# Decoder layer: self-attention, cross-attention and ternary gated feed-forward

A Trainium2 kernel in raw Bass, and a series of changes to it. Each change is traced through the code, then its result is given.

The kernel runs a setup block, a projection block and then one attention block each for self-attention and cross-attention, the last of which also holds the ternary feed-forward. The projection works on eight groups of four batches through `over_groups`, while attention works on 32 batches through `over_units`, a software pipeline with peeled first units, a hardware loop and drain units. PE does the matmuls and transposes, ACT the exponentials and many PSUM copies, DVE the maxima, normalisation and residuals, Pool many of the low-part subtractions and SP most of the DMAs. Two-deep SBUF buffers and eight shared PSUM banks carry the data. Inside a block the engines are ordered by explicit semaphore counts, which the loops compute from the group or unit index.

## The inputs

The reference program's inputs, by name, type and shape:

~~~text
x: float32 [32, 128, 256]
ctx_1024: float32 [32, 128, 256]
fside_BxSxS2_0: float32 [32, 128, 128]
mask_BxS2_ff1: float32 [32, 128]
L0_attn_Wq: float32 [256, 256]
L0_attn_Wk: float32 [256, 256]
L0_attn_Wv: float32 [256, 256]
L0_attn_Wo: float32 [256, 256]
L0_xattn_Wq: float32 [256, 256]
L0_xattn_bq: float32 [256]
L0_xattn_Wk: float32 [256, 256]
L0_xattn_bk: float32 [256]
L0_xattn_Wv: float32 [256, 256]
L0_xattn_bv: float32 [256]
L0_xattn_Wo: float32 [256, 256]
L0_xattn_bo: float32 [256]
L0_ffn_w_gate: float32 [1024, 256]
L0_ffn_w_up: float32 [1024, 256]
L0_ffn_w_down: float32 [256, 1024]
~~~

## The kernel

This version passes the check below. Parts that the changes do not touch are left out, as marked.

~~~python
from contextlib import ExitStack
import numpy as np
import concourse.bass as bass
from concourse import mybir
F32 = mybir.dt.float32
F32R = mybir.dt.float32r
F16 = mybir.dt.float16
BF16 = mybir.dt.bfloat16
ALU = mybir.AluOpType
ACT = mybir.ActivationFunctionType
AXX = mybir.AxisListType.X
P = 128
B, T, D = 32, 128, 256
H, DH = 16, 16
KT = D // P
INNER = 1024
IT = INNER // P
HG = 4
NG = H // HG
VW = DH + 1
SLOTS = 4
PART_OF_SLOT = {"q": (0, 0, 1, 1), "k": (0, 1, 0, 1)}
EPS = 1e-5
SCALE = DH ** -0.5
NEG = -1e30
MAGIC = 1.5 * 2.0 ** 23
QMAX = 127.0
GB = 4
NGRP = B // GB
LOOP_FIRST, LOOP_LAST = 1, B // 4 - 1
class Unit:
    def __init__(self, i, u):
        self.i, self.u = i, u
    def n(self, k=0, times=1):
        return self.i * (4 * times) + (self.u + k) * times
    def half(self, k, times):
        return self.i * (2 * times) + (self.u + k) // 2 * times
    def par(self, k=0):
        return (self.u + k) % 2
    def pair_par(self, k=0):
        return (self.u + k) // 2 % 2
    def has(self, k):
        return not isinstance(self.i, int) or 0 <= 4 * self.i + self.u + k < B
def over_units(eng, unit, drain):
    for u in range(4 * LOOP_FIRST):
        unit(Unit(u // 4, u % 4))
    with eng.Fori(LOOP_FIRST, LOOP_LAST) as i:
        for u in range(4):
            unit(Unit(i, u))
    for n in range(4 * LOOP_LAST, B + drain):
        unit(Unit(n // 4, n % 4))
def wait(eng, sem, value):
    if not isinstance(value, int) or value > 0:
        eng.wait_ge(sem, value)
def link(eng, ins, sem, value):
    ins.then_inc(sem, 1)
    eng.wait_ge(sem, value)
class Memory:
    pass
# ... lines 60 to 63 left out
def setup_block(nc, m, a):
    with ExitStack() as ctx:
        def sb(name, shape, dt):
            return ctx.enter_context(nc.sbuf_tensor(name, shape, dt))
        def sem(name):
            return ctx.enter_context(nc.semaphore(name))
# ... lines 70 to 94 left out
        def _(sp):
            for n in ("gate", "up", "down"):
                sp.dma_start(raw[n][:, :].rearrange("p (k n) -> p k n", n=a[n].shape[1]),
                             a[n].rearrange("(k p) n -> p k n", p=P)).then_inc(ffn_loaded, 16)
        @block.scalar
        def _(act):
            for dst, src in loads:
                act.dma_start(dst, src).then_inc(loaded, 16)
            act.wait_ge(loaded, 16 * len(loads))
            nc.scalar.copy(m.ident[:, :], consts[:, 0:P]).then_inc(act_step, 1)
            nc.scalar.copy(m.ident_bf[:, :], consts[:, 0:P]).then_inc(act_step, 1)
            nc.scalar.copy(m.causal[:, :, :], consts[:, P:3 * P].rearrange("p (s t) -> p s t", s=2)).then_inc(act_step, 1)
            nc.scalar.copy(m.head_rows[:, :, :], sel_raw[:, :].rearrange("p (h t) -> p h t", t=P)).then_inc(act_step, 1)
            act.wait_ge(act_step, 4)
        @block.gpsimd
        def _(pool):
            nc.gpsimd.memset(ones[:, :], 1.0).then_inc(ones_set, 1)
            nc.gpsimd.memset(m.minus_half[:, :], -0.5).then_inc(ones_set, 1)
            nc.gpsimd.memset(m.eps_col[:, :], EPS).then_inc(ones_set, 1)
            pool.wait_ge(ones_set, 3)
        @block.tensor
        def _(pe):
            pe.wait_ge(ones_set, 1)
            pe.wait_ge(sizes_done, 3)
            nc.tensor.matmul(m.bank[0][:, 0:3], ones[:, :], sizes[:, :], start=True, stop=True).then_inc(sums_done, 1)
        @block.vector
        def _(dve):
            dve.wait_ge(ffn_loaded, 48)
            for j, n in enumerate(("gate", "up", "down")):
                nc.vector.tensor_reduce(sizes[:, j:j + 1], raw[n][:, :], AXX, ALU.add,
                                        apply_absolute_value=True).then_inc(sizes_done, 1)
            dve.wait_ge(sums_done, 1)
            link(dve, nc.vector.tensor_scalar(m.mean_size[:, :], m.bank[0][:, 0:3], 1.0 / (INNER * D), 1e-5,
                                              ALU.mult, ALU.max), step, 1)
            link(dve, nc.vector.reciprocal(inv[:, :], m.mean_size[:, :]), step, 2)
            for j, n in enumerate(("gate", "up", "down")):
                r = raw[n][:, :]
                link(dve, nc.vector.tensor_scalar(r, r, inv[:, j:j + 1], MAGIC, ALU.mult, ALU.add), step, 3 + 3 * j)
                link(dve, nc.vector.tensor_scalar(r, r, MAGIC, 1.0, ALU.subtract, ALU.min), step, 4 + 3 * j)
                link(dve, nc.vector.tensor_scalar(m.ternary[n][:, :, :].rearrange("p k n -> p (k n)"), r, -1.0, None,
                                                  ALU.max), step, 5 + 3 * j)
            link(dve, nc.vector.tensor_scalar(m.gate_col[:, :], m.mean_size[:, 0:1], 0.5 / QMAX, None, ALU.mult), step, 12)
            link(dve, nc.vector.scalar_tensor_tensor(out=m.prod_col[:, :], in0=m.gate_col[:, :], scalar=1.0 / QMAX,
                                                in1=m.mean_size[:, 1:2], op0=ALU.mult, op1=ALU.mult), step, 13)
            link(dve, nc.vector.tensor_scalar(m.down_col[:, :], m.mean_size[:, 2:3], 1.0 / QMAX, None, ALU.mult), step, 14)
            dve.wait_ge(loaded, 16 * len(loads))
            link(dve, nc.vector.tensor_scalar(m.key_neg[:, :], m.key_neg[:, :], 0.0, NEG, ALU.is_equal, ALU.mult), step, 15)
            link(dve, nc.vector.tensor_scalar(m.key_col[:, :], m.key_col[:, :], 0.0, NEG, ALU.is_equal, ALU.mult), step, 16)
            link(dve, nc.vector.tensor_scalar(m.nan_col[:, :], m.nan_col[:, :], 0.0, 3e38, ALU.is_equal, ALU.mult), step, 17)
            link(dve, nc.vector.tensor_scalar(m.nan_col[:, :], m.nan_col[:, :], 3e38, 0.0, ALU.mult, ALU.mult), step, 18)
            for j in range(2):
                for v in (m.v_self, m.v_cross):
                    nc.vector.memset(v[j][:, :, :, 1, DH], 0.0)
                    nc.vector.memset(v[j][:, :, :, 0, DH], 1.0)
            nc.vector.memset(inv[:, 0:1], 0.0).then_inc(step, 1)
            dve.wait_ge(step, 19)
def projection_block(nc, m, a):
    with ExitStack() as ctx:
        def sb(name, shape, dt):
            return ctx.enter_context(nc.sbuf_tensor(name, shape, dt))
        def sem(name):
            return ctx.enter_context(nc.semaphore(name))
        TOK = GB * T
# ... lines 158 to 165 left out
        ve = sb("ve", [P, GB], F32)
        rstd = sb("rstd", [P, GB], F32)
        x_in = [sem(f"x_in{j}") for j in range(2)]
        c_in = [sem(f"c_in{j}") for j in range(2)]
        stored = [sem(f"stored{j}") for j in range(2)]
        ln_step, ve_ready, rs_ready, h_ready = sem("ln_step"), sem("ve_ready"), sem("rs_ready"), sem("h_ready")
        t_ps, ht_ready = sem("t_ps"), sem("ht_ready")
        q_ps, k_ps, v_ps, k2_ps, v2_ps = sem("q_ps"), sem("k_ps"), sem("v_ps"), sem("k2_ps"), sem("v2_ps")
        q_hi, q_lo, k_hi, k_lo = sem("q_hi"), sem("q_lo"), sem("k_hi"), sem("k_lo")
        v_hi, v_lo = sem("v_hi"), sem("v_lo")
        k2_full, k2_hi, k2_lo = sem("k2_full"), sem("k2_hi"), sem("k2_lo")
        v2_full, v2_hi, v2_lo = sem("v2_full"), sem("v2_hi"), sem("v2_lo")
        block = ctx.enter_context(nc.Block())
        STORES = 8 * 16
        def over_groups(eng, unit):
            with eng.Fori(0, NGRP // 2 - 1) as i:
                for v in range(2):
                    unit(i, v, True)
            unit(NGRP // 2 - 1, 0, True)
            unit(NGRP // 2 - 1, 1, False)
        @block.sync
        def _(sp):
            def load(i, v):
                j = i * 2 + v
                sp.dma_start(m.x[:, bass.ts(j, GB), :], a["x"][bass.ts(j, GB)].rearrange("b t d -> t b d")).then_inc(x_in[v], 16)
                sp.dma_start(ctx_t[v][:, :, :], a["ctx_t"][:, bass.ts(j, TOK)].rearrange("(k p) t -> p k t", p=P)).then_inc(c_in[v], 16)
            def store(i, v):
                j = i * 2 + v
                sp.wait_ge(q_lo, j * 2 + 2)
                sp.wait_ge(k2_lo, j * 2 + 2)
                sp.wait_ge(k_lo, j * 2 + 2)
                for n in ("q1", "k1", "k2"):
                    for s in range(2):
                        sp.dma_start(m.scratch[n][s, :, bass.ts(j, TOK)].rearrange("(k p) t -> p k t", p=P),
                                     part[n][v][:, s, :, :]).then_inc(stored[v], 16)
                sp.wait_ge(v_lo, j * 2 + 2)
                sp.wait_ge(v2_lo, j * 2 + 2)
                for n, t in (("v1", m.v_self), ("v2", m.v_cross)):
                    sp.dma_start(m.scratch[n][bass.ts(j, GB)].rearrange("b t f -> t b f"),
                                 t[v][:, :, :, :, :].rearrange("p b h s d -> p b (h s d)")).then_inc(stored[v], 16)
            load(0, 0)
            load(0, 1)
            with sp.Fori(0, NGRP // 2 - 1) as i:
                for v in range(2):
                    sp.wait_ge(k2_ps, i * 4 + 2 * v + 2)
                    load(i + 1, v)
                    store(i, v)
            for v in range(2):
                store(NGRP // 2 - 1, v)
            for v in range(2):
                sp.wait_ge(stored[v], STORES * NGRP // 2)
        @block.tensor
        def _(pe):
            def turn(i, v):
                j = i * 2 + v
                pe.wait_ge(h_ready, j + 1)
                wait(pe, ht_ready, j * 2)
                for k in range(KT):
                    for b in range(GB):
                        last = nc.tensor.transpose(m.bank[6 + k][:, b * T:(b + 1) * T],
                                                   h[v][:, b, k * P:(k + 1) * P], m.ident[:, :])
                    last.then_inc(t_ps, 1)
            def width_major(w, rhs, banks, done):
                for mt in range(KT):
                    for k in range(KT):
                        last = nc.tensor.matmul(m.bank[banks + mt][:, :], m.wt[w][:, k, mt * P:(mt + 1) * P],
                                                rhs[:, k, :], start=(k == 0), stop=(k == KT - 1))
                    last.then_inc(done, 1)
            def token_major(w, lhs, banks, done):
                for b in range(GB):
                    for k in range(KT):
                        last = nc.tensor.matmul(m.bank[banks + b // 2][:, b % 2 * D:(b % 2 + 1) * D],
                                                lhs[:, k, b * T:(b + 1) * T], m.wt[w][:, k, :],
                                                start=(k == 0), stop=(k == KT - 1))
                    if b % 2:
                        last.then_inc(done, 1)
            def unit(i, v, more):
                j = i * 2 + v
                pe.wait_ge(ht_ready, j * 2 + 2)
                wait(pe, k_lo, j * 2)
                width_major("wq1", h_t[v], 0, q_ps)
                pe.wait_ge(c_in[v], i * 16 + 16)
                wait(pe, v2_full, j * 2)
                width_major("wk2", ctx_t[v], 2, k2_ps)
                pe.wait_ge(q_lo, j * 2 + 2)
                width_major("wk1", h_t[v], 0, k_ps)
                wait(pe, v_lo, j * 2)
                token_major("wv1", h_t[v], 4, v_ps)
                if more:
                    turn(i + (v + 1) // 2, (v + 1) % 2)
                pe.wait_ge(k2_full, j * 2 + 2)
                token_major("wv2", k_full, 2, v2_ps)
            turn(0, 0)
            over_groups(pe, unit)
        @block.scalar
        def _(act):
            def turned(i, v):
                j = i * 2 + v
                for k in range(KT):
                    act.wait_ge(t_ps, j * 2 + k + 1)
                    nc.scalar.copy(h_t[v][:, k, :], m.bank[6 + k][:, :]).then_inc(ht_ready, 1)
            def unit(i, v, more):
                j = i * 2 + v
                wait(act, stored[v], i * STORES)
                for mt in range(KT):
                    act.wait_ge(q_ps, j * 2 + mt + 1)
                    nc.scalar.mul(part["q1"][v][:, 0, mt, :], m.bank[mt][:, :], SCALE).then_inc(q_hi, 1)
                wait(act, k2_lo, j * 2)
                for mt in range(KT):
                    act.wait_ge(k2_ps, j * 2 + mt + 1)
                    nc.scalar.activation(k_full[:, mt, :], m.bank[2 + mt][:, :], ACT.Identity,
                                         bias=m.bias_k[:, mt:mt + 1]).then_inc(k2_full, 1)
                for mt in range(KT):
                    act.wait_ge(k_ps, j * 2 + mt + 1)
                    nc.scalar.copy(part["k1"][v][:, 0, mt, :], m.bank[mt][:, :]).then_inc(k_hi, 1)
                for c in range(2):
                    act.wait_ge(v_ps, j * 2 + c + 1)
                    nc.scalar.copy(m.v_self[v][:, 2 * c:2 * c + 2, :, 0, 0:DH],
                                   m.bank[4 + c][:, :].rearrange("p (b h d) -> p b h d", h=H, d=DH)).then_inc(v_hi, 1)
                if more:
                    turned(i + (v + 1) // 2, (v + 1) % 2)
                for c in range(2):
                    act.wait_ge(v2_full, j * 2 + c + 1)
                    nc.scalar.copy(m.v_cross[v][:, 2 * c:2 * c + 2, :, 0, 0:DH],
                                   v_full[:, 2 * c:2 * c + 2, :].rearrange("p b (h d) -> p b h d", d=DH)).then_inc(v2_hi, 1)
            turned(0, 0)
            over_groups(act, unit)
        @block.vector
        def _(dve):
            def row_stats(i, v):
                j = i * 2 + v
                for b in range(GB):
                    ins = nc.vector.bn_stats(stats[:, b, :], m.x[:, j * GB + b, :])
                link(dve, ins, ln_step, j * 2 + 1)
                wait(dve, h_ready, j)
            def norm(i, v):
                j = i * 2 + v
                for b in range(GB):
                    ins = nc.vector.bn_aggr(mv[:, b, :], stats[:, b, :])
                link(dve, ins, ln_step, j * 2 + 2)
                nc.vector.tensor_scalar(ve[:, :], mv[:, :, 1], EPS, None, ALU.add).then_inc(ve_ready, 1)
                dve.wait_ge(rs_ready, j + 1)
                wait(dve, t_ps, j * 2)
                for b in range(GB):
                    ins = nc.vector.tensor_scalar(h[v][:, b, :], m.x[:, j * GB + b, :], mv[:, b, 0:1],
                                                  rstd[:, b:b + 1], ALU.subtract, ALU.mult)
                ins.then_inc(h_ready, 1)
            def unit(i, v, more):
                j = i * 2 + v
                for mt in range(KT):
                    dve.wait_ge(q_hi, j * 2 + mt + 1)
                    nc.vector.scalar_tensor_tensor(out=part["q1"][v][:, 1, mt, :], in0=m.bank[mt][:, :], scalar=SCALE,
                                                   in1=part["q1"][v][:, 0, mt, :], op0=ALU.mult,
                                                   op1=ALU.subtract).then_inc(q_lo, 1)
                for mt in range(KT):
                    dve.wait_ge(k2_full, j * 2 + mt + 1)
                    nc.vector.tensor_copy(part["k2"][v][:, 0, mt, :], k_full[:, mt, :]).then_inc(k2_hi, 1)
                if more:
                    dve.wait_ge(x_in[(v + 1) % 2], (i + (v + 1) // 2) * 16 + 16)
                for mt in range(KT):
                    dve.wait_ge(k_hi, j * 2 + mt + 1)
                    nc.vector.tensor_tensor(part["k1"][v][:, 1, mt, :], m.bank[mt][:, :], part["k1"][v][:, 0, mt, :],
                                            ALU.subtract).then_inc(k_lo, 1)
                if more:
                    row_stats(i + (v + 1) // 2, (v + 1) % 2)
                for c in range(2):
                    dve.wait_ge(v_hi, j * 2 + c + 1)
                    nc.vector.tensor_tensor(m.v_self[v][:, 2 * c:2 * c + 2, :, 1, 0:DH],
                                            m.bank[4 + c][:, :].rearrange("p (b h d) -> p b h d", h=H, d=DH),
                                            m.v_self[v][:, 2 * c:2 * c + 2, :, 0, 0:DH], ALU.subtract).then_inc(v_lo, 1)
                if more:
                    norm(i + (v + 1) // 2, (v + 1) % 2)
                for c in range(2):
                    dve.wait_ge(v2_ps, j * 2 + c + 1)
                    wait(dve, v2_lo, j * 2)
                    nc.vector.tensor_tensor(v_full[:, 2 * c:2 * c + 2, :],
                                            m.bank[2 + c][:, :].rearrange("p (b d) -> p b d", d=D),
                                            m.bias_v[:, :].unsqueeze(1).to_broadcast([P, 2, D]),
                                            ALU.add).then_inc(v2_full, 1)
            dve.wait_ge(x_in[0], 16)
            row_stats(0, 0)
            norm(0, 0)
            over_groups(dve, unit)
        @block.gpsimd
        def _(pool):
            def rsqrt(i, v):
                j = i * 2 + v
                pool.wait_ge(ve_ready, j + 1)
                nc.gpsimd.tensor_tensor(rstd[:, :], ve[:, :], m.minus_half[:, :], ALU.pow).then_inc(rs_ready, 1)
            def unit(i, v, more):
                j = i * 2 + v
                for mt in range(KT):
                    pool.wait_ge(k2_hi, j * 2 + mt + 1)
                    nc.gpsimd.tensor_tensor(part["k2"][v][:, 1, mt, :], k_full[:, mt, :], part["k2"][v][:, 0, mt, :],
                                            ALU.subtract).then_inc(k2_lo, 1)
                if more:
                    rsqrt(i + (v + 1) // 2, (v + 1) % 2)
                for c in range(2):
                    pool.wait_ge(v2_hi, j * 2 + c + 1)
                    nc.gpsimd.tensor_tensor(m.v_cross[v][:, 2 * c:2 * c + 2, :, 1, 0:DH],
                                            v_full[:, 2 * c:2 * c + 2, :].rearrange("p b (h d) -> p b h d", d=DH),
                                            m.v_cross[v][:, 2 * c:2 * c + 2, :, 0, 0:DH], ALU.subtract).then_inc(v2_lo, 1)
            rsqrt(0, 0)
            over_groups(pool, unit)
def attention_block(nc, m, a, cross):
    tag = "x" if cross else "s"
    qn, kn, vn, wo = ("q2", "k2", "v2", "wo2") if cross else ("q1", "k1", "v1", "wo1")
    DRAIN = 3
    with ExitStack() as ctx:
        def sb(name, shape, dt):
            return ctx.enter_context(nc.sbuf_tensor(f"{tag}_{name}", shape, dt))
        def sem(name):
            return ctx.enter_context(nc.semaphore(f"{tag}_{name}"))
# ... lines 379 to 447 left out
        def _(sp):
            def load_stacks(pair, par):
                for name, dst in ((qn, qs[par]), (kn, ks[par])):
                    for s, part in enumerate(PART_OF_SLOT[name[0]]):
                        sp.dma_start(dst[s * DH:(s + 1) * DH, :, :],
                                     m.scratch[name][part, :, bass.ts(pair, 2 * T)].rearrange("(h d) t -> d h t", d=DH)
                                     ).then_inc(stack_in[par], 16)
            def load_v(b, par):
                sp.dma_start(v[par][:, :, :, :].rearrange("p h s d -> p (h s d)"),
                             m.scratch[vn][b]).then_inc(v_in[par], 16)
            def load_raw(src, dst, done, b, par):
                sp.dma_start(dst[par][:, :], a[src][b]).then_inc(done[par], 16)
            def unit(t):
                if cross and t.has(3):
                    sp.wait_ge(posn_ready, t.n(2))
                    load_raw("side", raw_n, rawn_in, t.n(3), t.par(3))
                if cross and t.has(2):
                    sp.wait_ge(post_mid, t.n(1))
                    load_raw("side_t", raw_t, rawt_in, t.n(2), t.par(2))
                if t.has(2):
                    sp.wait_ge(pv_done, t.n(1))
                    load_v(t.n(2), t.par(2))
                if t.u % 2 and t.has(3):
                    sp.wait_ge(st_ready, t.n(1, NG))
                    load_stacks(t.half(3, 1), t.pair_par(3))
                if not cross and t.u % 2 == 0 and t.has(-4):
                    sp.wait_ge(q_lo, t.half(-2, 1))
                    for s in range(2):
                        sp.dma_start(m.scratch["q2"][s, :, bass.ts(t.half(-4, 1), 2 * T)].rearrange("(k p) t -> p k t", p=P),
                                     q_part[t.pair_par(-4)][:, s, :, :]).then_inc(q_stored[t.pair_par(-4)], 16)
                if cross and t.has(-3):
                    sp.wait_ge(out_ready, t.n(-2))
                    sp.dma_start(a["out"][t.n(-3)], m.x[:, t.n(-3), :]).then_inc(out_done, 16)
            if cross:
                for b in range(2):
                    load_raw("side", raw_n, rawn_in, b, b)
                    load_raw("side_t", raw_t, rawt_in, b, b)
            for p in range(2):
                load_stacks(p, p)
                load_v(p, p)
            if cross:
                sp.wait_ge(posn_ready, 1)
                load_raw("side", raw_n, rawn_in, 2, 0)
            over_units(sp, unit, DRAIN + (not cross))
            if cross:
                sp.wait_ge(out_done, 16 * B)
            else:
                for j in range(2):
                    sp.wait_ge(q_stored[j], 32 * B // 4)
        @block.tensor
        def _(pe):
            def scores(t, k, g):
                bank, par, half = s_bank[g % 2], t.pair_par(k), t.par(k) * T
                wait(pe, max_done, t.n(k, NG) + g - 1)
                if g == 0:
                    pe.wait_ge(stack_in[par], pair_count(t, k))
                    wait(pe, mt_ready, t.n(k))
                    if cross:
                        pe.wait_ge(posn_ready, t.n(k + 1))
                if g == 1 and k == 1:
                    if cross and t.has(-4):
                        pe.wait_ge(out_ready, t.n(-3))
                    if not cross and t.u % 2 == 0 and t.has(-4):
                        pe.wait_ge(q_full_ready, t.half(-2, 1))
                if cross:
                    nc.tensor.matmul(bank[:, :], ident_r[:, :], over_heads(pos_n[t.par(k)][:, :]),
                                     start=True, stop=False, skip_group_check=True)
                else:
                    nc.tensor.matmul(bank[:, :], m.ident_bf[:, :], over_heads(m.causal[:, 0, :]),
                                     start=True, stop=False, skip_group_check=True)
                for j in range(HG):
                    hd = g * HG + j
                    last = nc.tensor.matmul(bank[:, j * T:(j + 1) * T], qs[par][:, hd, half:half + T],
                                            ks[par][:, hd, half:half + T], start=False, stop=(j == HG - 1),
                                            skip_group_check=True)
                last.then_inc(s_ready, 1)
# ... lines 524 to 528 left out
            def turned_scores(t, g):
                bank, par, half = st_bank[g % 2], t.pair_par(), t.par() * T
                wait(pe, exp_done, t.n(0, NG) + g - 1)
                if g == 0:
                    pe.wait_ge(mt_ready, t.n(1))
# ... lines 534 to 555 left out
            def weighted_values(t, g):
                pe.wait_ge(pl_done, t.n(0, NG) + g + 1)
                if g == 0:
                    pe.wait_ge(v_in[t.par()], t.half(0, 16) + 16)
                    wait(pe, y_ready, t.n(0))
                for j in range(HG):
                    hd = g * HG + j
# ... lines 563 to 567 left out
                if g == NG - 1:
                    last.then_inc(pv_done, 1)
            def turn_y(t):
                pe.wait_ge(y_ready, t.n(0))
# ... lines 572 to 581 left out
                    last = nc.tensor.matmul(w_bank[:, D:2 * D], y_t[:, k, :], m.wt[wo][:, k, :],
                                            start=(k == 0), stop=(k == KT - 1))
                last.then_inc(wo_done, 1)
            def turn_h(t):
                pe.wait_ge(h_ready, t.n(0))
                for k in range(KT):
                    if cross:
                        last = nc.tensor.transpose(w_bf[:, k * T:(k + 1) * T], hq[:, k * P:(k + 1) * P], m.ident_bf[:, :])
                    else:
                        last = nc.tensor.transpose(w_bank[:, k * T:(k + 1) * T], h[:, k * P:(k + 1) * P], m.ident[:, :])
                last.then_inc(ht_ps, 1)
            def cross_queries(t):
                pe.wait_ge(ht_ready, t.n(-1))
                if t.has(1):
                    pe.wait_ge(max_done, t.n(2, NG))
                else:
                    wait(pe, q_full_ready, t.half(-3, 1))
                for mt in range(KT):
                    for k in range(KT):
                        last = nc.tensor.matmul(s_bank[1][:, mt * 2 * T:(mt + 1) * 2 * T],
                                                m.wt["wq2"][:, k, mt * P:(mt + 1) * P], h_t[t.pair_par(-3)][:, k, :],
                                                start=(k == 0), stop=(k == KT - 1))
                last.then_inc(q_ps, 1)
            def gate_up(t, j):
                if j == 0:
                    pe.wait_ge(ht_ready, t.n(-1))
                wait(pe, c_done, t.n(-2, 2) + j)
                for w, bank in (("gate", g_bank), ("up", u_bank)):
                    for k in range(KT):
                        last = nc.tensor.matmul(bank[:, :], hq_t[:, k, :], m.ternary[w][:, k, j * 512:(j + 1) * 512],
                                                start=(k == 0), stop=(k == KT - 1))
                last.then_inc(gu_ps, 1)
            def turn_c(t):
                pe.wait_ge(cq_ready, t.n(-2))
                if t.has(-2):
                    pe.wait_ge(ht_ready, t.n(-1))
                for j in range(IT):
                    last = nc.tensor.transpose(w_bf[:, j * T:(j + 1) * T], cq[:, j * P:(j + 1) * P], m.ident_bf[:, :])
                last.then_inc(ct_ps, 1)
            def down(t):
                pe.wait_ge(ct_ready, t.n(-2))
                if t.has(1):
                    pe.wait_ge(max_done, t.n(2, NG))
                else:
                    wait(pe, out_ready, t.n(-3))
                for j in range(IT):
                    last = nc.tensor.matmul(s_bank[1][:, 0:D], cq_t[:, j, :], m.ternary["down"][:, j, :],
                                            start=(j == 0), stop=(j == IT - 1))
                last.then_inc(d_ps, 1)
            def unit(t):
                for g in range(NG):
                    if t.has(1):
                        scores(t, 1, g)
                    if t.has(0):
                        turned_scores(t, g)
                        if g:
                            weighted_values(t, g - 1)
                    if g == 0 and cross:
                        if t.has(-3):
                            turn_c(t)
                        if t.has(-2):
                            gate_up(t, 0)
                    if g == 1 and t.has(-1):
                        turn_y(t)
                    if g == 1 and cross and t.has(-2):
                        gate_up(t, 1)
                    if g == 2 and t.has(-1):
                        project(t)
                if t.has(1):
                    turn_max(t, 1)
                if t.has(0):
                    weighted_values(t, NG - 1)
                if t.has(-1):
                    turn_h(t)
                if cross and t.has(-3):
                    down(t)
                if not cross and t.u % 2 and t.has(-3):
                    cross_queries(t)
# ... lines 660 to 667 left out
        def _(act):
            def maxima(t, k):
                act.wait_ge(mt_ps, t.n(k + 1))
                nc.scalar.copy(nm_t[:, :], mt_bf[0:2 * H, 0:T]).then_inc(mt_ready, 1)
            def exps(t, g):
                act.wait_ge(st_ready, t.n(0, NG) + g + 1)
                bank = st_bank[g % 2][:, :].rearrange("p (h t) -> p h t", t=T)
                nc.scalar.activation(p_hi[:, g * HG:(g + 1) * HG, :], bank, ACT.Exp)
                wait(act, pl_done, t.n(0, NG) + g - 1)
                nc.scalar.activation(p_full[g % 2][:, :, :], bank, ACT.Exp).then_inc(exp_done, 1)
            def unit(t):
                for g in range(NG):
                    if t.has(0):
                        exps(t, g)
                    if g == 0 and cross and t.has(-3):
                        act.wait_ge(ct_ps, t.n(-2))
                        nc.scalar.copy(cq_t[:, :, :], w_bf[:, :].rearrange("p (j t) -> p j t", t=T)).then_inc(ct_ready, 1)
                    if g < 2 and cross and t.has(-2):
                        if g == 0:
                            act.wait_ge(gs_ready, t.n(-1))
                        act.wait_ge(gu_ps, t.n(-2, 2) + g + 1)
                        nc.scalar.activation(tanh[:, :], g_bank[:, :], ACT.Tanh,
                                             scale=gate_scale[t.par(-2)][:, :]).then_inc(th_done, 1)
                    if g == 1 and t.has(-1):
                        act.wait_ge(yt_ps, t.n(0))
                        nc.scalar.copy(y_t[:, :, :], w_bank[:, 0:D].rearrange("p (k t) -> p k t", t=T)).then_inc(yt_ready, 1)
                if t.has(1):
                    maxima(t, 1)
                if cross and t.has(-2):
                    act.wait_ge(cr_ready, t.n(-1))
                    nc.scalar.activation(cq[:, :], c[:, :], ACT.Copy, bias=-MAGIC).then_inc(cq_ready, 1)
                if t.has(-1):
                    act.wait_ge(ht_ps, t.n(0))
                    if cross:
                        nc.scalar.copy(hq_t[:, :, :], w_bf[:, 0:D].rearrange("p (k t) -> p k t", t=T)).then_inc(ht_ready, 1)
                    else:
                        half = t.par(-1) * T
                        nc.scalar.copy(h_t[t.pair_par(-1)][:, :, half:half + T],
                                       w_bank[:, 0:D].rearrange("p (k t) -> p k t", t=T)).then_inc(ht_ready, 1)
                if not cross and t.u % 2 and t.has(-3):
                    act.wait_ge(q_full_ready, t.half(-1, 1))
                    if not isinstance(t.i, int) or t.n(-7) >= 0:
                        act.wait_ge(q_stored[t.pair_par(-3)], stored_count(t))
                    nc.scalar.copy(q_part[t.pair_par(-3)][:, 0, :, :], q_full[:, :, :]).then_inc(q_hi, 1)
            def stored_count(t):
                return t.i * 32 + (t.u - 3) // 4 * 32
            maxima(Unit(0, -1), 1)
            over_units(act, unit, DRAIN)
        @block.vector
        def _(dve):
            def row_max(t, k, g):
                dve.wait_ge(s_ready, t.n(k, NG) + g + 1)
                if g == 0:
                    wait(dve, nm_ready, t.n(k))
                nc.vector.tensor_reduce(neg_max[:, g * HG:(g + 1) * HG],
                                        s_bank[g % 2][:, :].rearrange("p (h t) -> p h t", t=T), AXX, ALU.max,
                                        negate=True).then_inc(max_done, 1)
            def split_max(t, k):
                dve.wait_ge(max_done, t.n(k + 1, NG))
                nc.vector.tensor_copy(nm[:, 0, :], neg_max[:, :]).then_inc(nm_step, 1)
            def split_rest(t, k):
                dve.wait_ge(nm_step, t.n(k + 1))
                nc.vector.tensor_tensor(nm[:, 1, :], neg_max[:, :], nm[:, 0, :], ALU.subtract).then_inc(nm_ready, 1)
            def normalise(t):
                dve.wait_ge(pv_done, t.n(0))
                yv = y_bank[:, 0:H * VW].rearrange("p (h d) -> p h d", d=VW)
                link(dve, nc.vector.tensor_scalar(l_safe[:, :], yv[:, :, DH], 1e-9, None, ALU.max), y_step, t.n(-1, 2) + 1)
# ... lines 735 to 737 left out
            LN = 7 if cross else 2
# ... lines 739 to 748 left out
            def row_stats(t):
                link(dve, nc.vector.bn_stats(stats[:, :], m.x[:, t.n(-1), :]), x_step, t.n(-1, LN) + 2)
                wait(dve, h_ready, t.n(-1))
            def row_moments():
                nc.vector.bn_aggr(mv[:, :], stats[:, :]).then_inc(ve_ready, 1)
# ... lines 754 to 770 left out
            def gated_product(t, j):
                if j == 0:
                    wait(dve, cq_ready, t.n(-2))
                dve.wait_ge(th_done, t.n(-2, 2) + j + 1)
                link(dve, nc.vector.scalar_tensor_tensor(out=gated[:, :], in0=tanh[:, :], scalar=1.0, in1=g_bank[:, :],
# ... lines 776 to 788 left out
            def output(t):
# ... lines 790 to 792 left out
                nc.vector.scalar_tensor_tensor(out=x, in0=s_bank[1][:, 0:D], scalar=down_scale[t.par(-3)][:, :], in1=x,
                                               op0=ALU.mult, op1=ALU.add).then_inc(out_ready, 1)
            def side_turned(t, k):
                par = t.par(k)
                dve.wait_ge(rawt_in[par], t.half(k, 16) + 16)
                wait(dve, post_ready, t.n(k))
                link(dve, nc.vector.tensor_scalar(pos_full[:, :], raw_t[par][:, :], m.key_col[:, bass.ds(t.n(k), 1)], None,
                                                  ALU.add), post_step, t.n(k + 1))
                wait(dve, st_ready, t.n(k - 1, NG))
                nc.vector.tensor_copy(pos_hi[par][:, :], pos_full[:, :]).then_inc(post_mid, 1)
            def unit(t):
                if t.has(-1):
                    normalise(t)
                if cross and t.has(1):
                    side_turned(t, 1)
                for g in range(NG):
                    if t.has(1):
                        row_max(t, 1, g)
                    if g < 2 and cross and t.has(-2):
                        gated_product(t, g)
                    if g == 2 and t.has(-1):
                        residual(t)
                if t.has(-1):
                    row_stats(t)
                if t.has(1):
                    split_max(t, 1)
                if t.has(-1):
                    row_moments()
                if t.has(1):
                    split_rest(t, 1)
                if t.has(-1):
                    next_rows(t)
                if cross and t.has(-2):
                    quantise_product(t)
                if cross and t.has(-3):
                    output(t)
                if not cross and t.u % 2 and t.has(-3):
                    dve.wait_ge(q_ps, t.half(-1, 1))
                    wait(dve, q_lo, t.half(-3, 1))
                    for mt in range(KT):
                        ins = nc.vector.tensor_scalar(q_full[:, mt, :], s_bank[1][:, mt * 2 * T:(mt + 1) * 2 * T],
                                                      m.bias_q[:, mt:mt + 1], SCALE, ALU.add, ALU.mult)
                    ins.then_inc(q_full_ready, 1)
            first = Unit(0, -1)
            if cross:
# ... lines 838 to 844 left out
        @block.gpsimd
        def _(pool):
            def side_rows(t, k):
                par = t.par(k)
                pool.wait_ge(rawn_in[par], t.half(k, 16) + 16)
                wait(pool, s_ready, t.n(k - 1, NG))
                nc.gpsimd.tensor_tensor(pos_n[par][:, :], raw_n[par][:, :], m.key_neg[:, bass.ts(t.n(k), T)],
                                        ALU.add).then_inc(posn_ready, 1)
            def side_rest(t, k):
                pool.wait_ge(post_mid, t.n(k + 1))
                nc.gpsimd.tensor_tensor(pos_lo[t.par(k)][:, :], pos_full[:, :], pos_hi[t.par(k)][:, :].bitcast(F32),
                                        ALU.subtract).then_inc(post_ready, 1)
            def add_bias(b):
                nc.gpsimd.tensor_tensor(m.x[:, b, :], m.x[:, b, :], m.bias_o[:, :], ALU.add).then_inc(bo_ready, 1)
            def unit(t):
                if cross and t.has(0):
                    add_bias(t.n(0))
                if cross and t.has(1):
                    side_rest(t, 1)
                for g in range(NG):
                    if t.has(0):
                        pool.wait_ge(exp_done, t.n(0, NG) + g + 1)
                        nc.gpsimd.tensor_tensor(p_lo[:, g * HG:(g + 1) * HG, :], p_full[g % 2][:, :, :],
                                                p_hi[:, g * HG:(g + 1) * HG, :], ALU.subtract).then_inc(pl_done, 1)
                    if g == 1 and cross and t.has(2):
                        side_rows(t, 2)
                if t.has(-1):
                    pool.wait_ge(ve_ready, t.n(0))
                    nc.gpsimd.tensor_tensor(ve[:, :], mv[:, 1:2], m.eps_col[:, :], ALU.add).then_inc(pool_step, 1)
                    pool.wait_ge(pool_step, t.n(0))
                    nc.gpsimd.tensor_tensor(rstd[:, :], ve[:, :], m.minus_half[:, 0:1], ALU.pow).then_inc(rs_ready, 1)
                if not cross and t.u % 2 and t.has(-3):
                    pool.wait_ge(q_hi, t.half(-1, 1))
                    nc.gpsimd.tensor_tensor(q_part[t.pair_par(-3)][:, 1, :, :], q_full[:, :, :],
                                            q_part[t.pair_par(-3)][:, 0, :, :], ALU.subtract).then_inc(q_lo, 1)
            if cross:
                first = Unit(0, -1)
                side_rows(first, 1)
                side_rows(first, 2)
                side_rest(first, 1)
            over_units(pool, unit, DRAIN)
def build(nc, a):
    m = Memory()
    with ExitStack() as ctx:
        def sb(name, shape, dt):
            return ctx.enter_context(nc.sbuf_tensor(name, shape, dt))
        m.bank = [ctx.enter_context(nc.psum_tensor(f"bank{j}", [P, 512], F32)) for j in range(8)]
# ... lines 892 to 905 left out
        m.scratch = {n: nc.dram_tensor("parts_" + n, (2, D, B * T), F16).ap() for n in ("q1", "k1", "q2", "k2")}
        m.scratch |= {n: nc.dram_tensor("parts_" + n, (B, T, H * 2 * VW), F16).ap() for n in ("v1", "v2")}
# ... lines 908 to 916 left out
def kernel(x, ctx_1024, fside_BxSxS2_0, mask_BxS2_ff1, L0_attn_Wq, L0_attn_Wk, L0_attn_Wv, L0_attn_Wo,
# ... lines 918 to 937 left out
    a = {n[3:]: nc.dram_tensor(n, v.shape, mybir.dt.from_np(v.dtype), kind="ExternalInput").ap() for n, v in arrays.items()}
    a["out"] = nc.dram_tensor("out_x", (B, T, D), F32, kind="ExternalOutput").ap()
# ... lines 940 to 943 left out
~~~

## The check

Each version is built for the chip and then run in the instruction-level simulator with its race detector on. The run must end, and the outputs must be finite and agree with the reference within bounds. A version can fail by a data race (a PSUM bank conflict among them), a semaphore race, a deadlock, NaN or inf, wrong values, a read of memory that it has not written, or a refusal by the build. The simulator fills memory that was never written with NaN and refuses most reads of bytes that still belong to an earlier tile.

## Change 1, to the kernel above

~~~diff
--- before.py
+++ after.py
@@ -178,7 +178,9 @@
         block = ctx.enter_context(nc.Block())
         STORES = 8 * 16
         def over_groups(eng, unit):
-            with eng.Fori(0, NGRP // 2 - 1) as i:
+            unit(0, 0, True)
+            unit(0, 1, True)
+            with eng.Fori(1, NGRP // 2 - 1) as i:
                 for v in range(2):
                     unit(i, v, True)
             unit(NGRP // 2 - 1, 0, True)
@@ -478,6 +480,9 @@
                 if cross and t.has(-3):
                     sp.wait_ge(out_ready, t.n(-2))
                     sp.dma_start(a["out"][t.n(-3)], m.x[:, t.n(-3), :]).then_inc(out_done, 16)
+            if not cross:
+                for j in range(2):
+                    sp.sem_inc(q_stored[j], 32)
             if cross:
                 for b in range(2):
                     load_raw("side", raw_n, rawn_in, b, b)
@@ -493,7 +498,7 @@
                 sp.wait_ge(out_done, 16 * B)
             else:
                 for j in range(2):
-                    sp.wait_ge(q_stored[j], 32 * B // 4)
+                    sp.wait_ge(q_stored[j], 32 * (B // 4 + 1))
         @block.tensor
         def _(pe):
             def scores(t, k, g):
@@ -706,11 +711,10 @@
                                        w_bank[:, 0:D].rearrange("p (k t) -> p k t", t=T)).then_inc(ht_ready, 1)
                 if not cross and t.u % 2 and t.has(-3):
                     act.wait_ge(q_full_ready, t.half(-1, 1))
-                    if not isinstance(t.i, int) or t.n(-7) >= 0:
-                        act.wait_ge(q_stored[t.pair_par(-3)], stored_count(t))
+                    act.wait_ge(q_stored[t.pair_par(-3)], stored_count(t))
                     nc.scalar.copy(q_part[t.pair_par(-3)][:, 0, :, :], q_full[:, :, :]).then_inc(q_hi, 1)
             def stored_count(t):
-                return t.i * 32 + (t.u - 3) // 4 * 32
+                return t.i * 32 + (t.u - 3) // 4 * 32 + 32
             maxima(Unit(0, -1), 1)
             over_units(act, unit, DRAIN)
         @block.vector
~~~

The change peels the first two groups out of the loop in `over_groups`, adds 32 to each `q_stored` semaphore before any store, and raises the matching waits by 32. Two things are to be checked: whether `stored_count` makes each write of `q_part` wait for the earlier store from that buffer, and whether the peeled calls of `unit` keep every semaphore count of the projection in step.

In self-attention SP stores each pair from `q_part` with two DMAs of 16, so a store adds 32, and pairs alternate between the two buffers. `sp.sem_inc(q_stored[j], 32)` runs before SP issues any DMA. ACT fills the buffer for pair p in unit 2p + 3, where `stored_count` now gives 32 * (p // 2) + 32: 32 for pairs 0 and 1, 64 for pairs 2 and 3. The initial 32 and the p // 2 earlier stores from that buffer make exactly this sum, so the write waits for all of them. The closing wait asks for 32 * 9 = 288, the initial 32 and eight stores per buffer.

With `NGRP` 8, the peeled calls take groups 0 and 1, `eng.Fori(1, NGRP // 2 - 1)` runs i = 1 and 2 for groups 2 to 5, and the last calls take 6 and 7. PE, ACT, DVE and Pool all run these eight units once, in order, with counts built from i and v. Zero counts, as in `wait(act, stored[v], i * STORES)`, are skipped by `wait`. SP's own loop still covers the same groups.

Verdict: it passes the check.

Result: the version passed the check.

## Change 2, to the kernel above

~~~diff
--- before.py
+++ after.py
@@ -594,8 +594,6 @@
                 pe.wait_ge(ht_ready, t.n(-1))
                 if t.has(1):
                     pe.wait_ge(max_done, t.n(2, NG))
-                else:
-                    wait(pe, q_full_ready, t.half(-3, 1))
                 for mt in range(KT):
                     for k in range(KT):
                         last = nc.tensor.matmul(s_bank[1][:, mt * 2 * T:(mt + 1) * 2 * T],
@@ -622,8 +620,6 @@
                 pe.wait_ge(ct_ready, t.n(-2))
                 if t.has(1):
                     pe.wait_ge(max_done, t.n(2, NG))
-                else:
-                    wait(pe, out_ready, t.n(-3))
                 for j in range(IT):
                     last = nc.tensor.matmul(s_bank[1][:, 0:D], cq_t[:, j, :], m.ternary["down"][:, j, :],
                                             start=(j == 0), stop=(j == IT - 1))
~~~

The change removes the waits that `cross_queries` and `down` make in units with no further scores, on `q_full_ready` and `out_ready`. Two things are to be checked: whether other waits order each late `cross_queries` after the read of `s_bank[1]` into `q_full`, and whether other waits order each late `down` after the previous unit's `output` has read `s_bank[1]`.

The late `cross_queries` run in units 31 and 33, for pairs 14 and 15. They keep `pe.wait_ge(ht_ready, t.n(-1))`, 30 and 32. ACT makes those increments in units 30 and 32, after its waits on `q_full_ready` for 14 in unit 29 and 15 in unit 31. Those counts mean that DVE has read pairs 13 and 14 out of `s_bank[1]`, so this place holds.

In cross-attention, unit 33's `output` reads `s_bank[1][:, 0:D]` for batch 30, and unit 34's `down` writes the same columns for batch 31. The read raises `out_ready`. In unit 34 PE runs only `turn_c` and `down`, which wait for `cq_ready` and `ct_ready` to reach 32. ACT makes `cq` in unit 33 behind `cr_ready`, for the product of `quantise_product(t)`, which DVE calls before `output(t)`. `scores` waits on `out_ready` only while batches remain; SP's wait leads only to `out_done`.

Nothing makes PE wait for that read. Its matmul can write the bank during DVE's read, a collision under the Trainium skill's page "PSUM — Partial Sum Buffer".

Verdict: it fails with a data race.

Result: the version failed with a data race.

~~~text
PsumBankConflict: PSUM bank conflict (core 0): PE WRITE(bank1) and the earlier DVE READ(bank1) both use PSUM bank 1, partitions 0-31, and nothing orders them: the earlier instruction is DVE instruction #1718 and engine PE is only synchronized with DVE instructions through #1717. Two engines may not access one 2048-byte PSUM bank within the same 32-partition quadrant at the same time, reads included and whether or not their bytes overlap (here partitions 0-127 on DVE and 0-127 on PE): the bank is one single-ported RAM per partition and the hardware does not arbitrate. On trn2 the NEFF runs to completion and NRT reports TRAINIUM_NC_ERROR_TYPE_PSUM_COLLISION (NRT_EXEC_COMPLETED_WITH_ERR, code 1004), a colliding read can return corrupted data and a colliding Activation or DVE write is mostly dropped; measured for every pairing of a PE write, an Activation read or write and a DVE read or write in one block, clean across quadrants and across banks. Order the two with a semaphore wait, or put them on different banks. (neuron-cc's scheduler fences such pairs, in a pass concourse does not run; Tile serializes the accesses to each PSUM bank.)
[cut]
~~~

## Change 3, to the kernel above

~~~diff
--- before.py
+++ after.py
@@ -594,8 +594,6 @@
                 pe.wait_ge(ht_ready, t.n(-1))
                 if t.has(1):
                     pe.wait_ge(max_done, t.n(2, NG))
-                else:
-                    wait(pe, q_full_ready, t.half(-3, 1))
                 for mt in range(KT):
                     for k in range(KT):
                         last = nc.tensor.matmul(s_bank[1][:, mt * 2 * T:(mt + 1) * 2 * T],
~~~

The change removes the wait on `q_full_ready` that `cross_queries` makes in units with no further scores. Two things are to be checked: whether the remaining waits order each late `cross_queries` after the vector engine's previous read of `s_bank[1]` into `q_full`, and whether they order it after the last `row_max` read of `s_bank[1]`.

`t.has(1)` fails from unit 31 on, so the late `cross_queries` are those of units 31 and 33, for pairs 14 and 15. They keep `pe.wait_ge(ht_ready, t.n(-1))`, which asks for 30 and 32. ACT raises `ht_ready` once per unit from unit 1, so these increments come from its units 30 and 32. Before them, in units 29 and 31, ACT has waited for `q_full_ready` to reach 14 and 15. That count rises when DVE has read a pair out of `s_bank[1]`, so the reads of pairs 13 and 14 are over before PE writes.

The last `row_max` on `s_bank[1]` is g = 3 of unit 30. In that unit `split_max` makes DVE wait for `max_done` 128, and `row_moments` then raises `ve_ready` to 30. Pool waits for this 30 in unit 30 before it starts unit 31, where its first `pl_done` makes 125. PE's `weighted_values` in unit 31 waits for 125, ahead of `cross_queries` in program order. Each late write therefore follows both of these reads.

Verdict: it passes the check.

Result: the version passed the check.

## Change 4, to the kernel above

~~~diff
--- before.py
+++ after.py
@@ -464,12 +464,12 @@
                 if cross and t.has(2):
                     sp.wait_ge(post_mid, t.n(1))
                     load_raw("side_t", raw_t, rawt_in, t.n(2), t.par(2))
-                if t.has(2):
-                    sp.wait_ge(pv_done, t.n(1))
-                    load_v(t.n(2), t.par(2))
                 if t.u % 2 and t.has(3):
                     sp.wait_ge(st_ready, t.n(1, NG))
                     load_stacks(t.half(3, 1), t.pair_par(3))
+                if t.has(1) and t.has(-1):
+                    sp.wait_ge(pv_done, t.n(0))
+                    load_v(t.n(1), t.par(1))
                 if not cross and t.u % 2 == 0 and t.has(-4):
                     sp.wait_ge(q_lo, t.half(-2, 1))
                     for s in range(2):
@@ -478,6 +478,9 @@
                 if cross and t.has(-3):
                     sp.wait_ge(out_ready, t.n(-2))
                     sp.dma_start(a["out"][t.n(-3)], m.x[:, t.n(-3), :]).then_inc(out_done, 16)
+            if not cross:
+                for j in range(2):
+                    sp.sem_inc(q_stored[j], 32)
             if cross:
                 for b in range(2):
                     load_raw("side", raw_n, rawn_in, b, b)
~~~

The change issues `load_v` one unit later and after `load_stacks`, and adds 32 to both `q_stored` semaphores at the start of self-attention. Two things are to be checked: whether each `load_v` follows the last read of its `v` buffer and still reaches `weighted_values` without a deadlock, and whether the waits on `q_stored` still cover the stores that they guard.

SP now issues `load_v` for batch n + 1 in units 1 to 30, behind `sp.wait_ge(pv_done, t.n(0))`. That count of n means `weighted_values` has finished batch n - 1, the last user of that buffer. In the same unit the earlier `st_ready` wait needs only turned scores up to batch n, and PE first needs batch n + 1 in its unit n + 1. SP thus waits on no PE unit that needs this load, and the place holds.

A store of a pair adds 32 to its `q_stored`, which now starts at 32, while `stored_count` is unchanged. For pair 15 ACT waits in unit 33 for 224 on `q_stored[1]`, which 32 and the six stores up to pair 11 supply. SP issues pair 13's store in unit 30, after that unit's `load_v`, the last of the block, so no later load completion vouches for its reads. ACT can overwrite `q_part[1]` while that DMA reads it.

The closing 256 likewise omits pairs 14 and 15, but SP reaches it only after pair 15's buffer has been written and its store issued.

Verdict: it fails with a data race.

Result: the version failed with a data race.

~~~text
RaceCondition: Single-core race (core 0)
WRITE(s_q_part1) without proper synchronization with prior op READ(s_q_part1) that updates s_q_stored1 to 240, but this WRITE only waited on s_q_stored1 >= 224. The prior op is SDMA packets on HWDGE queue of SP (qSPDynamicHW) engines 0,1,2,3,4,5,6,7,8,9,10,11,12,13,14,15 (#269 on engine 0).
Prior Instruction I-1206 :  SP DMACopy wait:S[s_q_lo]>=14 out=[dt.float16@parts_q2_set+3328:[[4096, 128], [524288, 2], [1, 256]]] in=[dt.float16@s_q_part1_set:[[1024, 128], [256, 2], [1, 256]]] queue=qSPDynamicHW mode=Copy oob_is_err=True cce_op=AluOpType.bypass single_packet=False ant_dge_precooked=True  update:S[s_q_stored1]+=16
[cut]
~~~
